# A change to a kernel

A Trainium2 kernel in Tile. Each change is traced through the code before it is run; then its result is given, and at the end why.

## The inputs

From the reference program:

~~~python
kernel_name = 'mk_prb_d1_jaxref_r2_d10c29'
_drawn_inputs = setup_inputs
def setup_inputs(seed: int=0):
    np.random.seed(seed)
    _w = jnp.asarray
    def _L0_attn_setup():
        import jax, jax.numpy as jnp
        import numpy as np
        B, S, D, H = (4, 1024, 512, 16)
        HD = D // H
        key = jax.random.key(seed)
        ks = jax.random.split(key, 5)
        s = 1.0 / np.sqrt(D)
        return {'x': jax.random.normal(ks[0], (B, S, D), dtype=jnp.float32), 'W_attn': jax.random.normal(ks[1], (D, 3 * D), dtype=jnp.float32) * s, 'b_attn': jnp.zeros((3 * D,), dtype=jnp.float32), 'W_proj': jax.random.normal(ks[2], (D, D), dtype=jnp.float32) * s, 'b_proj': jnp.zeros((D,), dtype=jnp.float32)}
    _L0_attn_in = _L0_attn_setup()
    def _L0_ffn_setup():
        import jax, jax.numpy as jnp
        import numpy as np
        BLOCK = 16
        _GRID = jnp.array([0.0, 0.5, 1.0, 1.5, 2.0, 3.0, 4.0, 6.0], dtype=jnp.float32)
        _MID = jnp.array([0.25, 0.75, 1.25, 1.75, 2.5, 3.5, 5.0], dtype=jnp.float32)
        def fp4_quant_dequant(x):
            shape = x.shape
            xb = x.reshape(shape[:-1] + (shape[-1] // BLOCK, BLOCK))
            scale = jnp.max(jnp.abs(xb), axis=-1, keepdims=True) / 6.0
            scale = jnp.maximum(scale, jnp.float32(1e-12))
            xn = xb / scale
            idx = jnp.searchsorted(_MID, jnp.abs(xn))
            q = _GRID[idx] * jnp.sign(xn) * scale
            return q.reshape(shape)
        def fp4_linear(x, w):
            xq = fp4_quant_dequant(x)
            wq = fp4_quant_dequant(w)
            return jnp.einsum('bsk,nk->bsn', xq, wq)
        key = jax.random.key(seed)
        k1, k2, k3, k4 = jax.random.split(key, 4)
        H, I = (512, 1408)
        x = jax.random.normal(k1, (4, 2048, H), dtype=jnp.float32)
        w_gate = jax.random.normal(k2, (I, H), dtype=jnp.float32) * 0.02
        w_up = jax.random.normal(k3, (I, H), dtype=jnp.float32) * 0.02
        w_down = jax.random.normal(k4, (H, I), dtype=jnp.float32) * 0.02
        return {'x': x, 'w_gate': w_gate, 'w_up': w_up, 'w_down': w_down}
    _L0_ffn_in = _L0_ffn_setup()
    _d = {'L0_attn_x': _L0_attn_in['x'], 'L0_attn_W_attn': _L0_attn_in['W_attn'], 'L0_attn_b_attn': _L0_attn_in['b_attn'], 'L0_attn_W_proj': _L0_attn_in['W_proj'], 'L0_attn_b_proj': _L0_attn_in['b_proj'], 'L0_ffn_w_gate': _L0_ffn_in['w_gate'], 'L0_ffn_w_up': _L0_ffn_in['w_up'], 'L0_ffn_w_down': _L0_ffn_in['w_down']}
    _x0 = _d['L0_attn_x']
    _d['L0_attn_x'] = jax.random.normal(jax.random.fold_in(jax.random.key(seed), 1), (8, 1024, 512), dtype=_x0.dtype)
    del _x0
    return _d
def setup_inputs(seed=0):
    import zlib
    import numpy as np
    out = dict(_drawn_inputs(seed))
    spreads = {'L0_attn_b_attn': (0.0, 0.1), 'L0_attn_b_proj': (0.0, 0.1)}
    factors = {}
    for name, (base, spread) in spreads.items():
        noise = np.random.default_rng([zlib.crc32(name.encode()), seed]).standard_normal(out[name].shape)
        drawn = base * np.exp(spread * noise) if base else spread * noise
        out[name] = jnp.asarray(drawn.astype(out[name].dtype))
    for name, factor in factors.items():
        out[name] = (out[name] * factor).astype(out[name].dtype)
    return out
~~~

## The kernel

This version passes the check below.

~~~python
from contextlib import ExitStack
import concourse.bass as bass
import concourse.tile as tile
from concourse import mybir
from concourse.masks import make_causal_mask, make_identity
from concourse._compat import with_exitstack
F32 = mybir.dt.float32
F32R = mybir.dt.float32r
BF16 = mybir.dt.bfloat16
I32 = mybir.dt.int32
AF = mybir.ActivationFunctionType
ALU = mybir.AluOpType
AX = mybir.AxisListType
PSUM = bass.MemoryType.PSUM
DRAM = bass.MemoryType.DRAM
P = 128
HEADS = 16
BLOCK = 16
EPS = 1e-5
MASKED = -1e30
@with_exitstack
def kernel_body(
    ctx: ExitStack,
    tc: tile.TileContext,
    x: bass.AP,
    w_attn: bass.AP,
    b_attn: bass.AP,
    w_proj: bass.AP,
    b_proj: bass.AP,
    w_gate: bass.AP,
    w_up: bass.AP,
    w_down: bass.AP,
    out: bass.AP,
):
    nc = tc.nc
    B, S, D = x.shape
    I = w_gate.shape[0]
    HD = D // HEADS
    NC = D // P
    NI = I // P
    NT = S // P
    QT = 2
    QW = QT * P
    HPC = P // HD
    HU = 2
    NU = HEADS // HU
    assert NU == NT
    QG = 4
    W = QG * P
    VW = HD + 1
    AHEAD = 10
    SCALE = HD**-0.5
    CW = 4 * P
    chunks = [(c, min(CW, I - c)) for c in range(0, I, CW)]
    const = ctx.enter_context(tc.tile_pool(name="const", bufs=1))
    p1 = ctx.enter_context(tc.tile_pool(name="p1", bufs=1))
    p2 = ctx.enter_context(tc.tile_pool(name="p2", bufs=2))
    p3 = ctx.enter_context(tc.tile_pool(name="p3", bufs=3))
    p4 = ctx.enter_context(tc.tile_pool(name="p4", bufs=4))
    p5 = ctx.enter_context(tc.tile_pool(name="p5", bufs=5))
    p8 = ctx.enter_context(tc.tile_pool(name="p8", bufs=8))
    dram = ctx.enter_context(tc.tile_pool(name="dram", bufs=3, space=DRAM))
    ps_s = ctx.enter_context(tc.tile_pool(name="ps_s", bufs=2, space=PSUM))
    ps_w = ctx.enter_context(tc.tile_pool(name="ps_w", bufs=2, space=PSUM))
    ps_g = ctx.enter_context(tc.tile_pool(name="ps_g", bufs=2, space=PSUM))
    ps_a = ctx.enter_context(tc.tile_pool(name="ps_a", bufs=1, space=PSUM))
    ident = const.tile([P, P], F32, name="ident")
    make_identity(nc, ident)
    mask = const.tile([P, P], F32, name="mask")
    make_causal_mask(nc, mask, mask_val=MASKED)
    power = const.tile([P, 1], F32, name="power")
    nc.gpsimd.memset(power, -0.5)
    pick_f = p1.tile([P, HPC, P], F32, name="full")
    pick = const.tile([P, HPC, P], F32R, name="pick")
    nc.gpsimd.memset(pick_f, 0.0)
    for k in range(HPC):
        nc.gpsimd.memset(pick_f[k * HD : (k + 1) * HD, k, :], 1.0)
    nc.vector.tensor_copy(pick, pick_f)
    shifts, v_outs = [], []
    for k in range(2):
        sh = const.tile([P, QG, P], F32, name=f"shift{k}")
        nc.gpsimd.memset(sh, 0.0)
        shifts.append(sh)
        v = const.tile([P, QT, HEADS // 2, VW], F32, name=f"v{k}")
        nc.gpsimd.memset(v, 1.0)
        v_outs.append(v)
    bqk = const.tile([P, 2, NC], F32, name="bqk")
    bv = const.tile([P, NC], F32, name="bv")
    bp = const.tile([P, D], F32, name="bp")
    wgT = const.tile([P, NC, I], F32, name="wgT")
    wuT = const.tile([P, NC, I], F32, name="wuT")
    wdT = const.tile([P, NI, D], F32, name="wdT")
    wa_in = w_attn.rearrange("(c p) f -> p c f", p=P)
    wp_in = w_proj.rearrange("(c p) f -> p c f", p=P)
    def weights(src, col):
        wa = p2.tile([P, NC, 2 * P], F32, name="wa")
        nc.sync.dma_start(out=wa, in_=src[:, :, col : col + 2 * P])
        return wa
    def load_biases():
        nc.sync.dma_start(out=bqk, in_=b_attn[0 : 2 * D].rearrange("(s c p) -> p s c", p=P, c=NC))
        nc.vector.tensor_scalar_mul(bqk[:, 0, :], bqk[:, 0, :], SCALE)
        nc.sync.dma_start(out=bv, in_=b_attn[2 * D : 3 * D].rearrange("(c p) -> p c", p=P))
        nc.sync.dma_start(out=bp, in_=b_proj.partition_broadcast(P))
        wide = p1.tile([P, NC, P], F32, name="xqT")
        nc.vector.tensor_copy(wide, bv.unsqueeze(2).broadcast_to([P, NC, P]))
        for half in range(2):
            wp = weights(wp_in, half * 2 * P)
            pb = ps_g.tile([P, 2 * P], F32, name="g")
            for c in range(NC):
                nc.tensor.matmul(pb, lhsT=wide[:, c, :], rhs=wp[:, c, :], start=(c == 0), stop=(c == NC - 1))
            cols = slice(half * 2 * P, (half + 1) * 2 * P)
            nc.vector.tensor_tensor(bp[:, cols], pb, bp[:, cols], ALU.add)
    def quantised(src, w, xs):
        nb = w // BLOCK
        blocks = lambda a: a.rearrange("p (n e) -> p n e", e=BLOCK)
        spread = lambda a: a.unsqueeze(2).broadcast_to([P, nb, BLOCK])
        scale = p4.tile([P, CW // BLOCK], F32, name="scale")[:, :nb]
        inv = p4.tile([P, CW // BLOCK], F32, name="inv")[:, :nb]
        nc.vector.tensor_reduce(scale, blocks(src), AX.X, ALU.max, apply_absolute_value=True)
        nc.vector.tensor_scalar(scale, scale, 1.0 / 6.0, 1e-12, ALU.mult, ALU.max)
        nc.vector.reciprocal(inv, scale)
        nc.vector.tensor_scalar_mul(inv, inv, 1.0 - 2.0**-24)
        step = p2.tile([P, CW], F32, name="step")[:, :w]
        nc.vector.tensor_tensor(blocks(xs), blocks(src), spread(inv), ALU.mult)
        nc.vector.tensor_scalar(
            step.bitcast(I32), xs.bitcast(I32), 0x7F800000, None, ALU.bitwise_and
        )
        nc.vector.tensor_scalar(step, step, 1.0, 1.5 * 2.0**22, ALU.max, ALU.mult)
        nc.vector.tensor_tensor(xs, xs, step, ALU.add)
        nc.vector.tensor_tensor(xs, xs, step, ALU.subtract)
        nc.vector.tensor_tensor(blocks(xs), blocks(xs), spread(scale), ALU.mult)
        return xs
    def transposed(dst, src, n, engine):
        pt = ps_g.tile([P, 512], F32, name="g")
        for i in range(n):
            nc.tensor.transpose(pt[:, i * P : (i + 1) * P], src[:, i * P : (i + 1) * P], ident)
        engine(dst, pt[:, : n * P].rearrange("p (n e) -> p n e", e=P))
    def quantise_weight(src, dst):
        rows, cols = src.shape
        for r in range(rows // P):
            for c in range(0, cols, CW):
                w = min(CW, cols - c)
                raw = p2.tile([P, CW], F32, name="hid")[:, :w]
                nc.sync.dma_start(out=raw, in_=src[r * P : (r + 1) * P, c : c + w])
                wq = quantised(raw, w, raw)
                transposed(
                    dst[:, c // P : (c + w) // P, r * P : (r + 1) * P], wq, w // P, nc.scalar.copy
                )
    def prepare(tl):
        b, t = tl.b, tl.t
        i = t % QT
        xt = p2.tile([P, D], F32, name="xt")
        nc.sync.dma_start(out=xt, in_=x[b, t * P : (t + 1) * P, :])
        stats = p4.tile([P, 6], F32, name="stats")
        mv = p4.tile([P, 2], F32, name="mv")
        rstd = p4.tile([P, 1], F32, name="rstd")
        nc.vector.bn_stats(stats, xt)
        nc.vector.bn_aggr(mv, stats)
        nc.vector.tensor_scalar_add(rstd, mv[:, 1:2], EPS)
        nc.gpsimd.tensor_tensor(rstd, rstd, power, ALU.pow)
        xn = xt
        nc.vector.tensor_scalar(xn, xt, mv[:, 0:1], rstd, ALU.subtract, ALU.mult)
        xq = quantised(xn, D, p1.tile([P, CW], F32, name="xs"))
        yield 0.0
        if i == 0:
            tl.batch.xnT = p1.tile([P, NC, QW], F32, name="xnT")
        transposed(tl.batch.xnT[:, :, i * P : (i + 1) * P], xn, NC, nc.scalar.copy)
        yield 0.5
        xqT = p1.tile([P, NC, P], F32, name="xqT")
        transposed(xqT, xq, NC, nc.scalar.copy)
        tl.xq = dram.tile([P, NC, P], F32, name="xq_kept", bufs=AHEAD + 4)
        nc.sync.dma_start(out=tl.xq, in_=xqT)
        yield 0.5
        if i == QT - 1:
            yield from project(tl.batch, t // QT)
    def project(batch, g):
        xnT = batch.xnT
        for s in range(2):
            for f in range(0, NC, 2):
                wa = weights(wa_in, s * D + f * P)
                pq = ps_g.tile([P, 2, QW], F32, name="g")
                for j in range(2):
                    for c in range(NC):
                        nc.tensor.matmul(
                            pq[:, j, :],
                            lhsT=wa[:, c, j * P : (j + 1) * P],
                            rhs=xnT[:, c, :],
                            start=(c == 0),
                            stop=(c == NC - 1),
                        )
                full = p1.tile([P, 2, QW], F32, name="full")
                for j in range(2):
                    nc.scalar.activation(
                        full[:, j, :],
                        pq[:, j, :],
                        AF.Identity,
                        bias=bqk[:, s, f + j : f + j + 1],
                        scale=SCALE if s == 0 else 1.0,
                    )
                high = p1.tile([P, 2, QW], F32R, name="high")
                low = p1.tile([P, 2, QW], F32R, name="low")
                nc.vector.tensor_copy(high, full)
                nc.vector.tensor_tensor(low, full, high.bitcast(F32), ALU.subtract)
                for piece, part in ((0, high), (1, low)):
                    nc.sync.dma_start(
                        out=batch.qk[s, piece, f : f + 2, :, g * QW : (g + 1) * QW].rearrange("f p t -> p f t"),
                        in_=part.bitcast(F32),
                    )
                yield 3.4
        for f in range(0, NC, 2):
            wa = weights(wa_in, 2 * D + f * P)
            pv = ps_g.tile([P, QT, 2 * P], F32, name="g")
            for i in range(QT):
                for c in range(NC):
                    nc.tensor.matmul(
                        pv[:, i, :],
                        lhsT=xnT[:, c, i * P : (i + 1) * P],
                        rhs=wa[:, c, :],
                        start=(c == 0),
                        stop=(c == NC - 1),
                    )
            v = v_outs[f // 2]
            nc.scalar.copy(v[:, :, :, :HD], pv.rearrange("p i (h d) -> p i h d", d=HD))
            h0 = f * HPC
            nc.sync.dma_start(
                out=batch.v[g * QT : (g + 1) * QT, :, h0 : h0 + HEADS // 2, :].rearrange("t p h e -> p t h e"),
                in_=v,
            )
            yield 3.4
    def load_unit(un):
        b, u = un.b, un.u
        f, r0 = u * HU // HPC, u * HU % HPC
        for name, s, pieces, lst in (("qs", 0, (0, 0, 1, 1), un.qs), ("ks", 1, (0, 1, 0, 1), un.ks)):
            for h in range(2):
                tl = p5.tile([P, HU, W], F32R, name=name)
                for g, piece in enumerate(pieces):
                    nc.sync.dma_start(
                        out=tl.bitcast(F32)[g * HD : (g + 1) * HD],
                        in_=un.batch.qk[s, piece, f, r0 * HD : (r0 + HU) * HD, h * W : (h + 1) * W].rearrange(
                            "(r d) t -> d r t", d=HD
                        ),
                    )
                lst.append(tl)
        for h in range(2):
            v = p5.tile([P, QG, HU, VW], F32, name="vs")
            nc.sync.dma_start(
                out=v,
                in_=un.batch.v[h * QG : (h + 1) * QG, :, u * HU : (u + 1) * HU, :].rearrange("t p h e -> p t h e"),
            )
            un.vs.append(v)
    def maxima(un):
        NK = NT * HU
        neg = p2.tile([P, NK], F32, name="neg")
        more = p2.tile([P, NK // 2], F32, name="more")
        for t in range(NT):
            Q, i = t // QG, t % QG
            for r in range(HU):
                k = t * HU + r
                for h in range(Q + 1):
                    n = W if h < Q else (i + 1) * P
                    sc = ps_s.tile([P, W], F32, name="s")
                    nc.tensor.matmul(
                        sc[:, :n],
                        lhsT=un.qs[Q][:, r, i * P : (i + 1) * P],
                        rhs=un.ks[h][:, r, :n],
                        start=True,
                        stop=True,
                    )
                    if h == Q:
                        nc.vector.tensor_tensor(sc[:, n - P : n], sc[:, n - P : n], mask, ALU.add)
                    dst = neg[:, k : k + 1] if h == 0 else more[:, k - NK // 2 : k - NK // 2 + 1]
                    nc.vector.tensor_reduce(dst, sc[:, :n], AX.X, ALU.max, negate=True)
                    yield n * 0.00044
        nc.vector.tensor_tensor(neg[:, NK // 2 :], neg[:, NK // 2 :], more, ALU.min)
        high = p2.tile([P, NK], F32R, name="neg_high")
        nc.vector.tensor_copy(high, neg)
        sh = shifts[un.n % 2]
        parts = sh.rearrange("p i (q r e) -> p q i r e", q=2, e=HD)
        as_parts = lambda a: a.rearrange("p (q i r) -> p q i r", q=2, r=HU)
        for q in range(2):
            nc.vector.tensor_copy(parts[:, q, :, :, 0], as_parts(high.bitcast(F32))[:, q])
            nc.vector.tensor_tensor(
                parts[:, q, :, :, 1], as_parts(neg)[:, q], as_parts(high.bitcast(F32))[:, q], ALU.subtract
            )
        yield 0.0
        pt = ps_g.tile([P, W], F32, name="g")
        for i in range(QG):
            nc.tensor.transpose(pt[:, i * P : (i + 1) * P], sh[:, i, :], ident)
        un.shT = p2.tile([P, W], F32R, name="shT")
        nc.scalar.copy(un.shT, pt)
        yield 0.5
    def weigh(un):
        f, r0 = un.u * HU // HPC, un.u * HU % HPC
        for Q in range(2):
            y = ps_a.tile([P, W], F32, name="y")
            last = (Q + 1) * QG - 1
            waiting = []
            def weighted():
                spent = 0.35
                for j, r, pr, q0 in waiting:
                    h, jj = j // QG, j % QG
                    nc.tensor.matmul(
                        y[r * 2 * HD : r * 2 * HD + VW, q0:],
                        lhsT=un.vs[h][:, jj, r, :],
                        rhs=pr[:, q0:],
                        start=(j == 0),
                        stop=(j == last),
                        skip_group_check=True,
                    )
                    spent += (W - q0) * 0.00088
                return spent
            for j in range(last + 1):
                h, jj = j // QG, j % QG
                q0 = jj * P if h == Q else 0
                fresh = []
                for r in range(HU):
                    w = ps_w.tile([P, W], F32, name="w")
                    nc.tensor.matmul(
                        w[:, q0:], lhsT=pick[:, Q * HU + r, :], rhs=un.shT[:, q0:], start=True, stop=False
                    )
                    nc.tensor.matmul(
                        w[:, q0:],
                        lhsT=un.ks[h][:, r, jj * P : (jj + 1) * P],
                        rhs=un.qs[Q][:, r, q0:],
                        start=False,
                        stop=True,
                    )
                    pr = p8.tile([P, W], F32, name="pr")
                    nc.scalar.activation(pr[:, q0:], w[:, q0:], AF.Exp)
                    if h == Q:
                        nc.gpsimd.affine_select(
                            out=pr[:, q0 : q0 + P],
                            in_=pr[:, q0 : q0 + P],
                            compare_op=ALU.is_ge,
                            fill=0.0,
                            base=0,
                            pattern=[[1, P]],
                            channel_multiplier=-1,
                        )
                    fresh.append((j, r, pr, q0))
                yield (W - q0) * 0.00044 * 4
                if j % 2 == 1 and waiting:
                    yield weighted()
                    waiting = []
                waiting += fresh
            yield weighted()
            yu = p2.tile([P, W], F32, name="yu")
            for r in range(HU):
                nc.scalar.copy(yu[r * 2 * HD : r * 2 * HD + VW, :], y[r * 2 * HD : r * 2 * HD + VW, :])
            for r in range(HU):
                rows = (r0 + r) * HD
                nc.sync.dma_start(
                    out=un.batch.y[f, rows : rows + HD, Q * W : (Q + 1) * W], in_=yu[r * 2 * HD : r * 2 * HD + HD, :]
                )
                nc.sync.dma_start(
                    out=un.batch.sums[un.u, r : r + 1, Q * W : (Q + 1) * W],
                    in_=yu[r * 2 * HD + HD : r * 2 * HD + VW, :],
                )
            yield 0.0
        flat = HU * S // P
        over = lambda a: a.rearrange("r (p e) -> (r p) e", e=flat)
        z = p2.tile([P, flat], F32, name="z")
        nc.sync.dma_start(out=z, in_=over(un.batch.sums[un.u]))
        nc.vector.reciprocal(z, z)
        nc.sync.dma_start(out=over(un.batch.inverses[un.u]), in_=z)
    def network(tiles):
        before = None
        def down(job):
            tl, acc, hq, i0, w = job
            hqT = p2.tile([P, CW // P, P], F32, name="hqT")
            transposed(hqT[:, : w // P, :], hq, w // P, nc.scalar.copy)
            yield 0.5
            for j in range(w // P):
                i = i0 // P + j
                nc.tensor.matmul(
                    acc, lhsT=hqT[:, j, :], rhs=wdT[:, i, :], start=(i == 0), stop=(i == NI - 1)
                )
                if j % 2 == 1:
                    yield 1.7
            if i == NI - 1:
                nc.vector.tensor_tensor(tl.xr, acc, tl.xr, ALU.add)
                tl.part = dram.tile([P, D], F32, name="part_kept", bufs=2 * NT + 2)
                nc.sync.dma_start(out=tl.part, in_=tl.xr)
            yield 0.1
        for tl in tiles:
            xqT = p2.tile([P, NC, P], F32, name="xqT_in")
            nc.sync.dma_start(out=xqT, in_=tl.xq)
            tl.xr = p2.tile([P, D], F32, name="xr")
            nc.sync.dma_start(out=tl.xr, in_=x[tl.b, tl.t * P : (tl.t + 1) * P, :])
            nc.gpsimd.tensor_tensor(tl.xr, tl.xr, bp, ALU.add)
            for i0, w in chunks:
                gu = []
                hid = p2.tile([P, CW], F32, name="hid")[:, :w]
                for wT in (wgT, wuT):
                    pg = ps_g.tile([P, CW], F32, name="g")
                    for c in range(NC):
                        nc.tensor.matmul(
                            pg[:, :w],
                            lhsT=xqT[:, c, :],
                            rhs=wT[:, c, i0 : i0 + w],
                            start=(c == 0),
                            stop=(c == NC - 1),
                        )
                        if c == 1:
                            yield 1.7
                    if not gu:
                        nc.scalar.activation(hid, pg[:, :w], AF.Silu)
                    else:
                        nc.vector.tensor_tensor(hid, hid, pg[:, :w], ALU.mult)
                    gu.append(pg)
                    yield 1.7
                hq = quantised(hid, w, hid)
                if before is not None:
                    yield from down(before)
                if i0 == 0:
                    acc = ps_a.tile([P, D], F32, name="acc")
                before = (tl, acc, hq, i0, w)
        yield from down(before)
    def finish(tl):
        t = tl.t
        yT = p2.tile([P, NC, P], F32, name="yT")
        nc.sync.dma_start(out=yT, in_=tl.batch.y[:, :, t * P : (t + 1) * P].rearrange("f p t -> p f t"))
        inv = p1.tile([P, NC, P], F32, name="inv_y")
        for r in range(HPC):
            nc.sync.dma_start(
                out=inv[r * HD : (r + 1) * HD],
                in_=tl.batch.inverses.rearrange("u h t -> (u h) t")
                .rearrange("(f r) t -> r f t", r=HPC)[r, :, t * P : (t + 1) * P]
                .partition_broadcast(HD),
            )
        part = p2.tile([P, D], F32, name="part")
        nc.sync.dma_start(out=part, in_=tl.part)
        nc.vector.tensor_tensor(yT, yT, inv, ALU.mult)
        yield 0.0
        po = ps_g.tile([P, D], F32, name="g")
        for half in range(2):
            cols = slice(half * 2 * P, (half + 1) * 2 * P)
            wp = weights(wp_in, half * 2 * P)
            for c in range(NC):
                nc.tensor.matmul(po[:, cols], lhsT=yT[:, c, :], rhs=wp[:, c, :], start=(c == 0), stop=(c == NC - 1))
        nc.vector.tensor_tensor(part, po, part, ALU.add)
        nc.sync.dma_start(out=out[tl.b, t * P : (t + 1) * P, :], in_=part)
        yield 3.4
    class Batch:
        def __init__(self):
            self.qk = dram.tile([2, 2, NC, P, S], F32, name="qk_kept")
            self.v = dram.tile([NT, P, HEADS, VW], F32, name="v_kept")
            self.y = dram.tile([NC, P, S], F32, name="y_kept")
            self.sums = dram.tile([NU, HU, S], F32, name="sums_kept")
            self.inverses = dram.tile([NU, HU, S], F32, name="inv_kept")
    class Tile:
        def __init__(self, n):
            self.n, self.b, self.t = n, n // NT, n % NT
    class Unit:
        def __init__(self, n):
            self.n, self.b, self.u = n, n // NU, n % NU
            self.qs, self.ks, self.vs = [], [], []
    def run(step):
        for _ in step:
            pass
    def merge(streams):
        live = [[0.0, total, step] for step, total in streams]
        while live:
            s = min(live, key=lambda s: s[0] / s[1])
            try:
                s[0] += next(s[2])
            except StopIteration:
                live.remove(s)
    def up_to(step, total):
        spent = 0.0
        while spent < total:
            try:
                cost = next(step)
            except StopIteration:
                return
            spent += cost
            yield cost
    N = B * NT
    tiles = [Tile(n) for n in range(N)]
    units = [Unit(n) for n in range(N)]
    batches = []
    def begin(n):
        tl = tiles[n]
        if tl.t == 0:
            batches.append(Batch())
        tl.batch = batches[tl.b]
        return prepare(tl)
    load_biases()
    manual = tc.manual_schedule(engines={mybir.EngineType.PE})
    with manual:
        for n in range(AHEAD):
            run(begin(n))
            if n == 1:
                quantise_weight(w_gate, wgT)
                quantise_weight(w_up, wuT)
                quantise_weight(w_down, wdT)
        for un in units:
            un.batch = None
        net = network(tiles)
        TILE = sum(2 * (3.4 if w == CW else 2.6) + 0.6 + w // P * 0.86 for _, w in chunks)
        units[0].batch = batches[0]
        load_unit(units[0])
        units[1].batch = batches[0]
        load_unit(units[1])
        run(maxima(units[0]))
        for n in range(N):
            aside = []
            if n + 2 < N:
                units[n + 2].batch = batches[units[n + 2].b]
                load_unit(units[n + 2])
            if n + AHEAD < N:
                aside.append((begin(n + AHEAD), 21.5 if n % QT == QT - 1 else 1.0))
            if n >= NT + 1:
                aside.append((finish(tiles[n - NT - 1]), 3.4))
            streams = [(weigh(units[n]), 23.0), (up_to(net, TILE), TILE)] + aside
            if n + 1 < N:
                streams.append((maxima(units[n + 1]), 5.0))
            merge(streams)
        run(net)
        for n in range(N - NT - 1, N):
            run(finish(tiles[n]))
_INS = [
    "L0_attn_x",
    "L0_attn_W_attn",
    "L0_attn_b_attn",
    "L0_attn_W_proj",
    "L0_attn_b_proj",
    "L0_ffn_w_gate",
    "L0_ffn_w_up",
    "L0_ffn_w_down",
]
_OUTS = [((8, 1024, 512), "float32")]
def kernel(**inputs):
    import numpy as _np
    import concourse.bacc as _bacc
    import concourse.tile as _tile
    from concourse import mybir as _mybir
    from concourse.bass_utils import run_bass_kernel_spmd as _run
    nc = _bacc.Bacc("TRN2", target_bir_lowering=False, num_devices=1)
    arrays, args = {}, []
    for name in _INS:
        a = _np.ascontiguousarray(inputs[name])
        arrays[f"in_{name}_dram"] = a
        args.append(nc.dram_tensor(f"in_{name}_dram", a.shape, _mybir.dt.from_np(a.dtype), kind="ExternalInput").ap())
    for i, (shape, dtype) in enumerate(_OUTS):
        dt = _mybir.dt.from_np(_np.dtype(dtype))
        args.append(nc.dram_tensor(f"out_{i}_dram", shape, dt, kind="ExternalOutput").ap())
    with _tile.TileContext(nc) as tc:
        kernel_body(tc, *args)
    r = _run(nc, [arrays], core_ids=[0])
    got = tuple(r.results[0][f"out_{i}_dram"] for i in range(len(_OUTS)))
    return got[0]
~~~

## The check

Each version is built for the chip and then run in the instruction-level simulator with its race detector on. The run must end, and the outputs must be finite and agree with the reference within bounds. A version can fail by a data race, a semaphore race, a deadlock, NaN or inf, wrong values, a read of memory that it has not written, or a refusal by the build. The simulator fills memory that was never written with NaN and refuses most reads of bytes that still belong to an earlier tile. Tile gives a tile its slot at its first write; tiles of one tag take their slots in the order in which the code first writes them, while other ready work may be reordered; a deadlock over slots is found when the kernel is built.

## Change 1, to the kernel above

~~~diff
--- before.py
+++ after.py
@@ -1,3 +1,4 @@
+import itertools
 from contextlib import ExitStack
 import concourse.bass as bass
 import concourse.tile as tile
@@ -49,6 +50,7 @@
     W = QG * P
     VW = HD + 1
     AHEAD = 10
+    LAG = 5
     SCALE = HD**-0.5
     CW = 4 * P
     chunks = [(c, min(CW, I - c)) for c in range(0, I, CW)]
@@ -60,9 +62,7 @@
     p5 = ctx.enter_context(tc.tile_pool(name="p5", bufs=5))
     p8 = ctx.enter_context(tc.tile_pool(name="p8", bufs=8))
     dram = ctx.enter_context(tc.tile_pool(name="dram", bufs=3, space=DRAM))
-    ps_s = ctx.enter_context(tc.tile_pool(name="ps_s", bufs=2, space=PSUM))
-    ps_w = ctx.enter_context(tc.tile_pool(name="ps_w", bufs=2, space=PSUM))
-    ps_g = ctx.enter_context(tc.tile_pool(name="ps_g", bufs=2, space=PSUM))
+    ps_g = ctx.enter_context(tc.tile_pool(name="ps_g", bufs=6, space=PSUM))
     ps_a = ctx.enter_context(tc.tile_pool(name="ps_a", bufs=1, space=PSUM))
     ident = const.tile([P, P], F32, name="ident")
     make_identity(nc, ident)
@@ -140,15 +140,15 @@
         for r in range(rows // P):
             for c in range(0, cols, CW):
                 w = min(CW, cols - c)
-                raw = p2.tile([P, CW], F32, name="hid")[:, :w]
+                raw = p3.tile([P, CW], F32, name="hid")[:, :w]
                 nc.sync.dma_start(out=raw, in_=src[r * P : (r + 1) * P, c : c + w])
                 wq = quantised(raw, w, raw)
                 transposed(
                     dst[:, c // P : (c + w) // P, r * P : (r + 1) * P], wq, w // P, nc.scalar.copy
                 )
-    def prepare(tl):
+                yield 0.5
+    def normed(tl):
         b, t = tl.b, tl.t
-        i = t % QT
         xt = p2.tile([P, D], F32, name="xt")
         nc.sync.dma_start(out=xt, in_=x[b, t * P : (t + 1) * P, :])
         stats = p4.tile([P, 6], F32, name="stats")
@@ -158,21 +158,32 @@
         nc.vector.bn_aggr(mv, stats)
         nc.vector.tensor_scalar_add(rstd, mv[:, 1:2], EPS)
         nc.gpsimd.tensor_tensor(rstd, rstd, power, ALU.pow)
-        xn = xt
-        nc.vector.tensor_scalar(xn, xt, mv[:, 0:1], rstd, ALU.subtract, ALU.mult)
-        xq = quantised(xn, D, p1.tile([P, CW], F32, name="xs"))
+        nc.vector.tensor_scalar(xt, xt, mv[:, 0:1], rstd, ALU.subtract, ALU.mult)
+        return xt
+    def prepare(tl, ahead=True):
+        i = tl.t % QT
+        xn = normed(tl)
+        xq = quantised(xn, D, p1.tile([P, CW], F32, name="xs")) if ahead else None
         yield 0.0
         if i == 0:
             tl.batch.xnT = p1.tile([P, NC, QW], F32, name="xnT")
         transposed(tl.batch.xnT[:, :, i * P : (i + 1) * P], xn, NC, nc.scalar.copy)
         yield 0.5
+        if ahead:
+            yield from keep_quantised(tl, xq)
+        if i == QT - 1:
+            yield from project(tl.batch, tl.t // QT)
+    def prepare_late(tl):
+        xn = normed(tl)
+        xq = quantised(xn, D, p1.tile([P, CW], F32, name="xs"))
+        yield 1.0
+        yield from keep_quantised(tl, xq)
+    def keep_quantised(tl, xq):
         xqT = p1.tile([P, NC, P], F32, name="xqT")
         transposed(xqT, xq, NC, nc.scalar.copy)
-        tl.xq = dram.tile([P, NC, P], F32, name="xq_kept", bufs=AHEAD + 4)
+        tl.xq = dram.tile([P, NC, P], F32, name="xq_kept", bufs=AHEAD + LAG + 4)
         nc.sync.dma_start(out=tl.xq, in_=xqT)
         yield 0.5
-        if i == QT - 1:
-            yield from project(tl.batch, t // QT)
     def project(batch, g):
         xnT = batch.xnT
         for s in range(2):
@@ -242,7 +253,7 @@
                     )
                 lst.append(tl)
         for h in range(2):
-            v = p5.tile([P, QG, HU, VW], F32, name="vs")
+            v = p4.tile([P, QG, HU, VW], F32, name="vs")
             nc.sync.dma_start(
                 out=v,
                 in_=un.batch.v[h * QG : (h + 1) * QG, :, u * HU : (u + 1) * HU, :].rearrange("t p h e -> p t h e"),
@@ -258,7 +269,7 @@
                 k = t * HU + r
                 for h in range(Q + 1):
                     n = W if h < Q else (i + 1) * P
-                    sc = ps_s.tile([P, W], F32, name="s")
+                    sc = ps_g.tile([P, W], F32, name="g")
                     nc.tensor.matmul(
                         sc[:, :n],
                         lhsT=un.qs[Q][:, r, i * P : (i + 1) * P],
@@ -282,7 +293,7 @@
             nc.vector.tensor_tensor(
                 parts[:, q, :, :, 1], as_parts(neg)[:, q], as_parts(high.bitcast(F32))[:, q], ALU.subtract
             )
-        yield 0.0
+        yield 0.6
         pt = ps_g.tile([P, W], F32, name="g")
         for i in range(QG):
             nc.tensor.transpose(pt[:, i * P : (i + 1) * P], sh[:, i, :], ident)
@@ -314,7 +325,7 @@
                 q0 = jj * P if h == Q else 0
                 fresh = []
                 for r in range(HU):
-                    w = ps_w.tile([P, W], F32, name="w")
+                    w = ps_g.tile([P, W], F32, name="g")
                     nc.tensor.matmul(
                         w[:, q0:], lhsT=pick[:, Q * HU + r, :], rhs=un.shT[:, q0:], start=True, stop=False
                     )
@@ -364,58 +375,79 @@
         nc.vector.reciprocal(z, z)
         nc.sync.dma_start(out=over(un.batch.inverses[un.u]), in_=z)
     def network(tiles):
-        before = None
+        def turn(job):
+            job.hqT = p2.tile([P, CW // P, P], F32, name="hqT")
+            transposed(job.hqT[:, : job.w // P, :], job.hq, job.w // P, nc.scalar.copy)
+            yield 0.5
         def down(job):
-            tl, acc, hq, i0, w = job
-            hqT = p2.tile([P, CW // P, P], F32, name="hqT")
-            transposed(hqT[:, : w // P, :], hq, w // P, nc.scalar.copy)
-            yield 0.5
-            for j in range(w // P):
-                i = i0 // P + j
+            tl = job.tl
+            if job.i0 == 0:
+                tl.acc = ps_a.tile([P, D], F32, name="acc")
+            for j in range(job.w // P):
+                i = job.i0 // P + j
                 nc.tensor.matmul(
-                    acc, lhsT=hqT[:, j, :], rhs=wdT[:, i, :], start=(i == 0), stop=(i == NI - 1)
+                    tl.acc, lhsT=job.hqT[:, j, :], rhs=wdT[:, i, :], start=(i == 0), stop=(i == NI - 1)
                 )
                 if j % 2 == 1:
                     yield 1.7
             if i == NI - 1:
-                nc.vector.tensor_tensor(tl.xr, acc, tl.xr, ALU.add)
-                tl.part = dram.tile([P, D], F32, name="part_kept", bufs=2 * NT + 2)
-                nc.sync.dma_start(out=tl.part, in_=tl.xr)
+                xr = p3.tile([P, D], F32, name="res")
+                nc.sync.dma_start(out=xr, in_=x[tl.b, tl.t * P : (tl.t + 1) * P, :])
+                nc.gpsimd.tensor_tensor(xr, xr, bp, ALU.add)
+                nc.vector.tensor_tensor(xr, tl.acc, xr, ALU.add)
+                tl.part = dram.tile([P, D], F32, name="part_kept", bufs=NT + 6)
+                nc.sync.dma_start(out=tl.part, in_=xr)
             yield 0.1
-        for tl in tiles:
-            xqT = p2.tile([P, NC, P], F32, name="xqT_in")
-            nc.sync.dma_start(out=xqT, in_=tl.xq)
-            tl.xr = p2.tile([P, D], F32, name="xr")
-            nc.sync.dma_start(out=tl.xr, in_=x[tl.b, tl.t * P : (tl.t + 1) * P, :])
-            nc.gpsimd.tensor_tensor(tl.xr, tl.xr, bp, ALU.add)
-            for i0, w in chunks:
-                gu = []
-                hid = p2.tile([P, CW], F32, name="hid")[:, :w]
-                for wT in (wgT, wuT):
-                    pg = ps_g.tile([P, CW], F32, name="g")
-                    for c in range(NC):
-                        nc.tensor.matmul(
-                            pg[:, :w],
-                            lhsT=xqT[:, c, :],
-                            rhs=wT[:, c, i0 : i0 + w],
-                            start=(c == 0),
-                            stop=(c == NC - 1),
-                        )
-                        if c == 1:
-                            yield 1.7
-                    if not gu:
-                        nc.scalar.activation(hid, pg[:, :w], AF.Silu)
-                    else:
-                        nc.vector.tensor_tensor(hid, hid, pg[:, :w], ALU.mult)
-                    gu.append(pg)
+        def product(job, wT):
+            job.g = ps_g.tile([P, CW], F32, name="g")
+            for c in range(NC):
+                nc.tensor.matmul(
+                    job.g[:, : job.w],
+                    lhsT=job.tl.xqT[:, c, :],
+                    rhs=wT[:, c, job.i0 : job.i0 + job.w],
+                    start=(c == 0),
+                    stop=(c == NC - 1),
+                )
+                if c == 1:
                     yield 1.7
-                hq = quantised(hid, w, hid)
-                if before is not None:
-                    yield from down(before)
-                if i0 == 0:
-                    acc = ps_a.tile([P, D], F32, name="acc")
-                before = (tl, acc, hq, i0, w)
-        yield from down(before)
+            yield 1.7
+        def gated(job):
+            job.hid = p3.tile([P, CW], F32, name="hid")[:, : job.w]
+            nc.scalar.activation(job.hid, job.g[:, : job.w], AF.Silu)
+        def hidden(job):
+            nc.vector.tensor_tensor(job.hid, job.hid, job.g[:, : job.w], ALU.mult)
+            job.hq = quantised(job.hid, job.w, job.hid)
+        def jobs():
+            for tl in tiles:
+                tl.xqT = p3.tile([P, NC, P], F32, name="xqT_in")
+                nc.sync.dma_start(out=tl.xqT, in_=tl.xq)
+                for i0, w in chunks:
+                    yield Job(tl, i0, w)
+        stream = jobs()
+        older = []
+        while True:
+            pair = [job for job in (next(stream, None), next(stream, None)) if job is not None]
+            if not pair and not older:
+                return
+            for job in pair:
+                yield from product(job, wgT)
+            for job in pair:
+                gated(job)
+            if older:
+                yield from down(older[0])
+            for k, job in enumerate(pair):
+                yield from product(job, wuT)
+                hidden(job)
+                if k == 0 and older[1:]:
+                    yield from turn(older[1])
+            if older[1:]:
+                if not pair:
+                    yield from turn(older[1])
+                yield from down(older[1])
+            if pair:
+                yield 0.5
+                yield from turn(pair[0])
+            older = pair
     def finish(tl):
         t = tl.t
         yT = p2.tile([P, NC, P], F32, name="yT")
@@ -428,7 +460,7 @@
                 .rearrange("(f r) t -> r f t", r=HPC)[r, :, t * P : (t + 1) * P]
                 .partition_broadcast(HD),
             )
-        part = p2.tile([P, D], F32, name="part")
+        part = p3.tile([P, D], F32, name="res")
         nc.sync.dma_start(out=part, in_=tl.part)
         nc.vector.tensor_tensor(yT, yT, inv, ALU.mult)
         yield 0.0
@@ -448,6 +480,9 @@
             self.y = dram.tile([NC, P, S], F32, name="y_kept")
             self.sums = dram.tile([NU, HU, S], F32, name="sums_kept")
             self.inverses = dram.tile([NU, HU, S], F32, name="inv_kept")
+    class Job:
+        def __init__(self, tl, i0, w):
+            self.tl, self.i0, self.w = tl, i0, w
     class Tile:
         def __init__(self, n):
             self.n, self.b, self.t = n, n // NT, n % NT
@@ -479,45 +514,52 @@
     tiles = [Tile(n) for n in range(N)]
     units = [Unit(n) for n in range(N)]
     batches = []
-    def begin(n):
+    def begin(n, ahead=True):
         tl = tiles[n]
         if tl.t == 0:
             batches.append(Batch())
         tl.batch = batches[tl.b]
-        return prepare(tl)
-    load_biases()
-    manual = tc.manual_schedule(engines={mybir.EngineType.PE})
-    with manual:
+        return prepare(tl, ahead)
+    def weights_quantised():
+        for src, dst in ((w_gate, wgT), (w_up, wuT), (w_down, wdT)):
+            yield from quantise_weight(src, dst)
+    with tc.manual_schedule(engines={mybir.EngineType.PE, mybir.EngineType.Activation}):
+        load_biases()
         for n in range(AHEAD):
-            run(begin(n))
-            if n == 1:
-                quantise_weight(w_gate, wgT)
-                quantise_weight(w_up, wuT)
-                quantise_weight(w_down, wdT)
+            run(begin(n, n >= NT))
         for un in units:
             un.batch = None
+        PIECES = sum((w.shape[0] // P) * -(-w.shape[1] // CW) for w in (w_gate, w_up, w_down))
+        weights_steps = weights_quantised()
         net = network(tiles)
-        TILE = sum(2 * (3.4 if w == CW else 2.6) + 0.6 + w // P * 0.86 for _, w in chunks)
-        units[0].batch = batches[0]
-        load_unit(units[0])
-        units[1].batch = batches[0]
-        load_unit(units[1])
+        TILE = sum(2 * 3.4 * w / CW + 0.6 + w / P * 0.86 for _, w in chunks)
+        for n in range(2):
+            units[n].batch = batches[0]
+            load_unit(units[n])
         run(maxima(units[0]))
         for n in range(N):
-            aside = []
+            streams = []
             if n + 2 < N:
                 units[n + 2].batch = batches[units[n + 2].b]
                 load_unit(units[n + 2])
             if n + AHEAD < N:
-                aside.append((begin(n + AHEAD), 21.5 if n % QT == QT - 1 else 1.0))
+                streams.append((begin(n + AHEAD), 21.5 if n % QT == QT - 1 else 1.0))
             if n >= NT + 1:
-                aside.append((finish(tiles[n - NT - 1]), 3.4))
-            streams = [(weigh(units[n]), 23.0), (up_to(net, TILE), TILE)] + aside
+                streams.append((finish(tiles[n - NT - 1]), 3.4))
+            streams.append((weigh(units[n]), 23.0))
+            if n >= LAG:
+                streams.append((up_to(net, TILE), TILE))
+            else:
+                part = PIECES / LAG * 0.5
+                streams.append((up_to(weights_steps, part), part))
+                for tl in tiles[n * NT // LAG : (n + 1) * NT // LAG]:
+                    streams.append((prepare_late(tl), 1.5))
             if n + 1 < N:
-                streams.append((maxima(units[n + 1]), 5.0))
+                streams.append((maxima(units[n + 1]), 6.5))
             merge(streams)
-        run(net)
-        for n in range(N - NT - 1, N):
+        aside = [finish(tiles[n]) for n in range(N - NT - 1, N - LAG)]
+        merge([(net, LAG * TILE), (itertools.chain(*aside), 3.4 * len(aside))])
+        for n in range(N - LAG, N):
             run(finish(tiles[n]))
 _INS = [
     "L0_attn_x",
~~~

### Trace

1. Diff, hunk by hunk.
- `LAG = 5` and the `itertools` import are added.
- PSUM: `ps_s` and `ps_w` are removed. `ps_g` goes to 6 buffers with one tag, `g`, and `ps_a` keeps `y` and `acc`.
- `quantise_weight`: `hid` moves p2→p3, with a yield per piece.
- `prepare` is split into `normed`, `keep_quantised` and `prepare_late`. All quantising of x still uses p1 `xs` and `xqT`. `xq_kept` gets `bufs` 19.
- `vs` moves p5→p4. `maxima` and `weigh` use tag `g`.
- `network` becomes pairs of jobs: `xqT_in` p3, `res` p3 shared with `finish`, `part_kept` `bufs` 14.
- Driver: PE and Activation are manually ordered. Weights and late tiles run as streams in iterations 0 to 4, and the network starts at n=5.

2. PSUM space: each `g` tile is at most 2 KiB. The pools need 6 + 2 = 8 banks, the full PSUM as the Trainium skill's PSUM page states it. It fits.

3. SBUF bytes per partition, with tiles padded to 32.
- const: 3×22528 + 512 + 512 + 32 + 2048 + 4096 + 4224 + 32 + 32 + 2048 = 81120.
- p1: six tags of 2048 and `xnT` of 4096 give 16384.
- p2: `wa` 4096; `step`, `xt`, `shT`, `yu`, `hqT`, `yT` 12288; small ones 224. That is 16608×2 = 33216.
- p3: 3×3×2048 = 18432.
- p4: (352+1056)×4 = 5632.
- p5: 8192×5 = 40960.
- p8: 16384.
- The sum is 212128. The SBUF page gives 224−16, about 208 KiB (about 212,800 bytes), so about 700 bytes are left.

4. Do long-held `g` tiles exhaust six slots? `product(pair[0])` and `product(pair[1])` hold two until `gated`. Every user outside `product` (`pb`, `sc`, `w`, `pt`, `pq`, `pv`, `po`) traces its reader before its next yield. At most three are live in trace order, so no PE instruction needs a slot whose reader is traced later.

5. `vs` with 4 slots: at iteration n, `load_unit(units[n+2])` wants two while n and n+1 hold four. The two DMAs wait for `weigh(units[n])`, whose matmuls precede `weigh(units[n+2])` on PE. The sync queue is not manually ordered, so other DMAs may go ahead. No cycle.

6. Network order.
- First pair: gate products, `gated`, up products, `hidden`, `turn(pair[0])`. In the next pass `down(older[0])` reads that `hqT`, then `turn(older[1])` runs before `down(older[1])`. `hq` of the second job lives in `hid`: older[1] plus two new `hid` tiles make three, and p3 has three.
- Jobs run in sequence through `down`, so `acc` is reallocated only at `i0 == 0`, after the previous tile's last read is traced.
- 64×3 = 192 jobs is even, and the last pass with an empty pair does down, turn, down. It closes.

7. Are weights and `xq` written before `net` starts? PIECES = 11 + 11 + 12 = 34 and `part` = 3.4, so each iteration traces 7 pieces: 0.5×7 = 3.5 ≥ 3.4. Five iterations give 35 ≥ 34. Late slices of `tiles` are 0:1, 1:3, 3:4, 4:6 and 6:8, all eight. `net` starts at n=5. Nothing is read early.

8. DRAM tiles. `xq_kept` allocation order mixes tile 10 with tile 0, and 15 or so are live. `part_kept`: the part of tile n−5 is made at iteration n, and `finish` of tile n−9 reads then, so a handful are live.

9. New interleaving on `xs` (one buffer), iteration 0. Streams in order: `begin(10)` total 1.0 (call it A), `weigh` 23, weights 3.4, `prepare_late(tiles[0])` 1.5 (B), `maxima` 6.5. `merge` takes the lowest ratio, the earliest on a tie.
- A: `xs` A is written, `yield 0.0`. A again: xnT transposes, `yield 0.5`, ratio 0.5.
- `weigh`: ratio about 0.04. Weights piece 1: ratio 0.147.
- B starts at ratio 0: `quantised(xn, D, p1.tile(... "xs"))` is traced, `yield 1.0`, ratio 0.667.
- At 0.147 weights piece 2 is traced, with its PE transposes. Pieces at 0.294 and 0.441 follow.
- At 0.5 A resumes in `keep_quantised`, whose `transposed(xqT, xq, ...)` is the last read of `xs` A. At 0.667 B's transposes follow.

10. Is the order of A and B alone safe? `xs` B waits for A's PE transposes, which precede B's on PE. That pair has no cycle.

11. What about the weights pieces between them? `quantised` first writes `step` by `nc.vector.tensor_scalar(step.bitcast(I32), xs.bitcast(I32), ...)`, after the write of `blocks(xs)`. So `step` B cannot be written before `xs` B. Tag `step` is shared by all callers, and tiles of one tag are first written in code order, so piece 2's `step` comes after `step` B. The chain is:
- PE transposes of piece 2 need its `wq`, which needs `step` of piece 2;
- that needs `step` B, which needs `xs` B, which needs `xs` A released;
- that release needs A's transposes in `keep_quantised`;
- PE is under `tc.manual_schedule`, so those come after piece 2's transposes.
The chain closes on itself. Two `step` buffers do not help, because order blocks it, not the count.

12. Does any reordering open it? Vector is free, but the blocked links are tag order and the manual PE order. `hid` of piece 2 is a separate tile and does not touch the link. In the version before, `prepare` was the only x quantiser in a merge, and the weights were quantised between complete `run` calls, so no `xs` writer stood blocked ahead of another `step` user.

13. Iteration 1 repeats it: `prepare_late(tiles[1])` and `prepare_late(tiles[2])` both start at ratio 0. The second's `xs` waits for the first's transposes at 0.667, while weights pieces from 0.147 to 0.588 lie between.

14. Remaining: `pick_f` and `full` share p1 as before. `xr` in `down` is loaded before `bp` is added, and every reader follows its DMA. Activation order holds trace order, and each of its inputs is traced earlier. No value fault appears.

15. Weighing: space fits narrowly and the arithmetic is unchanged. The one fault is the slot cycle of step 11, met in iteration 0 and fixed by the printed `merge` order. It depends on the code-order rule for first writes of `step`. The forecast is a deadlock found at the build.

Verdict before the run: it deadlocks (chance of passing: 30 in 100).

### Result

The version deadlocked.

~~~text
DeadlockException: Deadlock detected!
Tile ks_1060 (needed by I-1061, InstDMACopy from kernel.py::248) is waiting for a slot of tag 'ks' (without tag= or offset=, a tile's tag is its name) of pool 'p5' (bufs=5); all of that tag's slots are held by ks_1055, ks_903, ks_908, ks_927, ks_932.
Tile vs_1065 (needed by I-1066, InstDMACopy from kernel.py::257) is waiting for a slot of tag 'vs' (without tag= or offset=, a tile's tag is its name) of pool 'p4' (bufs=4); all of that tag's slots are held by vs_913, vs_915, vs_937, vs_939.
Tile wa_1936 (needed by I-1937, InstDMACopy from kernel.py::97) is waiting for a slot of tag 'wa' (without tag= or offset=, a tile's tag is its name) of pool 'p2' (bufs=2); all of that tag's slots are held by wa_1748, wa_1838.
Tile xt_1661 (needed by I-1662, InstDMACopy from kernel.py::153) is waiting for a slot of tag 'xt' (without tag= or offset=, a tile's tag is its name) of pool 'p2' (bufs=2); all of that tag's slots are held by xt_1134, xt_1597.
Tile xs_1144 (needed by I-1152, InstTensorTensor from kernel.py::124) is waiting for a slot of tag 'xs' (without tag= or offset=, a tile's tag is its name) of pool 'p1' (bufs=1); all of that tag's slots are held by xs_1079.
Tile hid_1438 (needed by I-1439, InstDMACopy from kernel.py::144) is waiting for a slot of tag 'hid' (without tag= or offset=, a tile's tag is its name) of pool 'p3' (bufs=3); all of that tag's slots are held by hid_1230, hid_1302, hid_1366.
Tile qs_1573 (needed by I-1574, InstDMACopy from kernel.py::248) is waiting for a slot of tag 'qs' (without tag= or offset=, a tile's tag is its name) of pool 'p5' (bufs=5); all of that tag's slots are held by qs_1045, qs_1050, qs_898, qs_917, qs_922.
If the tiles on a line above must be live at the same time, raise bufs= for their tag or give some of them another tag.
  line 590, in kernel: with _tile.TileContext(nc) as tc:
~~~

## Trying a fix

Step 11 found it: xs_1144 waits for the sole slot of `xs`, held by xs_1079, and the other waits follow. The repair removes the late tile's `xs` request. Its `xt` has no later reader, so quantising in place does that without more SBUF.

~~~diff
--- before.py
+++ after.py
@@ -176,5 +176,5 @@
     def prepare_late(tl):
         xn = normed(tl)
-        xq = quantised(xn, D, p1.tile([P, CW], F32, name="xs"))
+        xq = quantised(xn, D, xn)
         yield 1.0
         yield from keep_quantised(tl, xq)
~~~

Only one `prepare` per merge now takes `xs`, so no writer waits in front of another `step`. Late tiles hold `xt` longer: iterations 1, 3 and 4 use three, but the first is transposed before the late ones start, leaving at most two for two slots. The arithmetic and the roughly 700 spare bytes stay. A fault hidden in the paired network or in the manual Activation order remains the main risk. Chance of passing: 87 in 100.

The patched version passed the check.

The pass confirms that the build orders the patched version, also where two late tiles run in one merge; it was not run on a chip. The patch cures the fault. It removes a tile request and keeps the late stream, giving up nothing of the change. Its one new wait is that the slot of a late tile's `xt` is now free only after that tile's transposes. Moving `xs` to two buffers does not fit: it needs 2048 bytes where about 700 are left. The paired network and Activation order were not tested alone.

## Why change 1 failed

The deciding rule is the stated one: tiles of one tag are first written in code order. A tile whose writer is held back therefore also holds back later tiles of its tag, even with a slot free. The order on PE comes from the code's `tc.manual_schedule`. Before the change, weights were quantised between complete `run` calls, and each merge held only one `prepare`, so no second `xs` was asked for before the first was read out.

On a chip. The build stops while the instructions are being ordered, so no program exists and nothing reaches a chip.

The trace in hindsight. Steps 9 and 11 decided it: the stream order, and the blocked `xs` that holds back `step` for pieces whose transposes stand ahead on PE. One side statement is false: step 8 says that the part of tile n−5 is made at iteration n. By the printed yields, `down` of tile 0's last chunk traces that part in the third pass of `network`, after about 45 units of cost, while `TILE` is about 30. So it is traced in iteration 6 and not 5. `finish` of tile 0 reads it at iteration 9, so the conclusion stands. The message does not print the `step` link, which rests on the stated rule for first writes. Step 13's cycle in iteration 1 follows from the code but was not run alone; the same patch removes it, as both late tiles drop `xs`. The patched version keeps the space and slot counts of steps 2 to 6, apart from the late tiles' `xs`, and its pass bears out that they fit.

To carry over. When generators are merged under a manual PE order and tiles held across a yield take all slots of a tag, check whether another generator asks for that tag before the last read that would free one, and whether its blocked write also holds back a shared tag needed by instructions traced in between.
